# A change to a kernel

A Trainium2 kernel in raw Bass. Each change is traced through the code before it is run; then its result is given, and at the end why.

## The inputs

From the reference program:

~~~python
kernel_name = 'mk_adj_ffn_d1_adj_r2_523c96'
~~~

The reference program's inputs, by name, type and shape:

~~~text
x: float32 [4096, 512]
adj: float32 [4096, 4096]
L0_gnn_key: float32 [4096, 512]
L0_gnn_value: float32 [4096, 512]
L0_gnn_Wq: float32 [512, 512]
L0_gnn_bq: float32 [512]
L0_gnn_Wk: float32 [512, 512]
L0_gnn_bk: float32 [512]
L0_gnn_Wv: float32 [512, 512]
L0_gnn_bv: float32 [512]
L0_gnn_Wm: float32 [512, 512]
L0_gnn_bm: float32 [512]
L0_ffn_Wg: float32 [512, 8]
L0_ffn_bg: float32 [8]
L0_ffn_We: float32 [8, 512, 512]
L0_ffn_be: float32 [8, 512]
~~~

## The kernel

This version passes the check below. Parts that the changes do not touch are left out, as marked.

~~~python
from contextlib import ExitStack
import concourse.bass as bass
from concourse import mybir
F32 = mybir.dt.float32
F16 = mybir.dt.float16
U32 = mybir.dt.uint32
ALU = mybir.AluOpType
ACT = mybir.ActivationFunctionType
AX_X = mybir.AxisListType.X
P = 128
NEG = -1e9
THRESHOLD = 1e-5
EPS = 1e-5
WS = 16.0
def graph_attention_moe_kernel(nc, x, adj, keyT, valueT, Wq, bq, Wk, bk, Wv, bv, WmT, bm, Wg, bg, WeT, be, outs):
    N, D = x.shape
    E = WeT.shape[0]
    KC = D // P
    T = N // P
    GT = D // P
# ... lines 21 to 23 left out
    C = N // CW
    MT = CW // P
    HALVES = len(outs)
    TH = T // HALVES
    NH = N // HALVES
    REGION = TH + 1
    DUMMY = E * REGION
    BLOCKS = (2 * NH + E * (P - 1)) // P
    SEQ = HALVES * BLOCKS
    LEAD, PAIRS = 29, 10
    OF_HALF = [0] * LEAD + [1] * LEAD + [0, 1] * PAIRS
    AHEAD = 2
    TOKS = 16
# ... lines 37 to 47 stand in the diff
    assert E * 2 == TH and E == C and CW == D
    PRIMED = 16
    SS = WS * float(N) ** 0.5
    assert D == 512 and GW == 512 and SS == 1024.0
    WORK = 17922
    ctx = ExitStack()
    with ctx:
        def sb(name, shape, dt):
            return ctx.enter_context(nc.sbuf_tensor(name, shape, dt))
        def sem(name):
            return ctx.enter_context(nc.semaphore(name))
        key_region = sb("key_region", [P, 2 * KC * N], F16)
        val_region = sb("val_region", [P, 2 * T * D], F16)
# ... lines 61 to 65 left out
        raw = val_region[:, 0:8 * KC * D].bitcast(F32).rearrange("p (w k d) -> p w k d", w=4, k=KC)
        wq_raw, wk_raw, wv_raw, wmT_raw = (raw[:, i] for i in range(4))
        w_split = val_region[:, 8 * KC * D:16 * KC * D].rearrange("p (w h k d) -> p w h k d", w=4, h=2, k=KC)
        wq, wk, wv, wmT = (w_split[:, i] for i in range(4))
        taken = [0]
        def carve(words):
            at = taken[0]
            taken[0] += words
            assert taken[0] <= WORK, taken
            return work[:, at:at + words]
        foldA = carve(KC * D).bitcast(F16).rearrange("p (h k d) -> p h k d", h=2, k=KC)
        foldV = carve(KC * D).bitcast(F16).rearrange("p (h k d) -> p h k d", h=2, k=KC)
        key_in = carve(KC * GW).rearrange("p (k n) -> p k n", k=KC)
        val_in = carve(KC * GW).rearrange("p (k n) -> p k n", k=KC)
        x_in = carve(GT * D).rearrange("p (t d) -> p t d", t=GT)
        vT = carve(KC * GW).bitcast(F16).rearrange("p (h k n) -> p h k n", h=2, k=KC)
        xnT = carve(KC * GW).bitcast(F16).rearrange("p (h k n) -> p h k n", h=2, k=KC)
        r_junk = carve(D)
        q_out = carve(KC * GW).bitcast(F16).rearrange("p (t h k n) -> p t h k n", t=GT, h=2, k=KC)
        g_row = carve(D)
# ... lines 86 to 95 left out
        prob = carve(2 * CW).rearrange("p (b n) -> p b n", b=2)
        q_in = carve(KC * P).bitcast(F16).rearrange("p (h k n) -> p h k n", h=2, k=KC)
        row_split = carve(D).bitcast(F16)
        row_hi_part, row_lo_part = row_split[:, 0:D], row_split[:, D:2 * D]
        ynT = carve(KC * P).bitcast(F16).rearrange("p (f n) -> p f n", f=2 * KC)
        x_res = carve(D)
        x1_out = carve(D)
        row_buf = carve(ROW)
        yn, row_id, row_gate = row_buf[:, 0:D], row_buf[:, D:D + 1], row_buf[:, D + 1:D + 2]
        q1_words = carve(KC * P)
        q_in1 = q1_words.bitcast(F16).rearrange("p (h k n) -> p h k n", h=2, k=KC)
        we_stage = q1_words[:, 0:WP]
        we_halves = q1_words[:, WP:2 * WP].bitcast(F16).rearrange("p (h o) -> p h o", h=2)
# ... lines 109 to 114 stand in the diff
        tokT = carve(YB * KC * P).bitcast(F16).rearrange("p (b h k n) -> p b h k n", b=YB, h=2, k=KC)
        y_tmp = carve(2 * D).rearrange("p (b d) -> p b d", b=2)
        assert taken[0] <= 12288
        moe_words = val_region[:, :].bitcast(F32)
        y_out = moe_words[:, 0:RING * D].rearrange("p (b d) -> p b d", b=RING)
        tok_in = [work[:, at:at + ROW] for at in range(12288, 12288 + YB * ROW, ROW)]
        tok_in += [moe_words[:, at:at + ROW] for at in range(RING * D, RING * D + (TOKS - YB) * ROW, ROW)]
        row_last = moe_words[:, RING * D + (TOKS - YB) * ROW:RING * D + (TOKS - YB + 1) * ROW]
        assert len(tok_in) == TOKS and 12288 + YB * ROW <= 14848
        ident = sb("ident", [P, P], F32)
        ones = sb("ones", [P, P], F32)
        neg_half = sb("neg_half", [P, GT], F32)
        c_row = sb("c_row", [P, D], F32)
# ... lines 128 to 154 left out
        top_idx = sb("top_idx", [P, 8], U32)
        top_idx_f = sb("top_idx_f", [P, 8], F32)
        gap = sb("gap", [P, 1], F32)
        egap = sb("egap", [P, 1], F32)
        den = sb("den", [P, 1], F32)
        gate = sb("gate", [P, 2], F32)
        pick = sb("pick", [P, 2, E], F32)
        u_parts = pick[:, :, :].rearrange("p a e -> p (a e)")[:, 0:2 * KC + 2].rearrange("p (k h) -> p k h", h=2)
        picked = sb("picked", [P, E], F16)
        tri = sb("tri", [P, P], F32)
        tri_half = sb("tri_half", [P, P], F16)
        ones_half = sb("ones_half", [P, P], F16)
        row_ids = sb("row_ids", [P, TH], F32)
# ... lines 168 to 190 stand in the diff
        tok_gate = lambda b: tok_gates[:, b:b + 1]
        ps = ctx.enter_context(nc.psum_tensor("ps", [P, 8, 512], F32))
        tr_bank = lambda i: ps[:, i % 4, :]
        mm_bank = lambda i: ps[:, 4 + i % 4, :]
        s_bank = lambda c: ps[:, c % SB, :]
        o_bank = ps[:, 4, :]
        o_last = ps[:, 3, :]
        gate_bank = ps[:, 6, 0:2 * E]
        rank_bank = ps[:, 6, 32:32 + E]
        count_bank = ps[:, 6, 48:48 + E]
        y_bank = lambda b: ps[:, b, :]
        tokT_bank = lambda b: ps[:, 5 + 2 * b, :]
        q_dram = nc.dram_tensor("q_scratch", (T, P, 2 * KC * P), F16, kind="Internal").ap()
        slots = [nc.dram_tensor(f"slots{h}", ((DUMMY + 1) * P, ROW), F32, kind="Internal").ap() for h in range(HALVES)]
# ... lines 205 to 281 left out
        pads_ready = sem("pads_ready")
# ... lines 283 to 289 left out
        ynT_loaded = sem("ynT_loaded")
        wg_hi = sem("wg_hi")
        wg_lo = sem("wg_lo")
        halves_ready = sem("halves_ready")
        gate_mm = sem("gate_mm")
        gate_step = sem("gate_step")
        egap_done = sem("egap_done")
        pick_step = sem("pick_step")
        rank_mm = sem("rank_mm")
        slot_step = sem("slot_step")
        gate_put = sem("gate_put")
        slotted = sem("slotted")
# ... lines 302 to 307 stand in the diff
        tokT_mm = sem("tokT_mm")
        tokT_hi = sem("tokT_hi")
        tokT_lo = sem("tokT_lo")
        y_mm = sem("y_mm")
        y_biased = sem("y_biased")
        y_scaled = sem("y_scaled")
        y_added = [sem(f"y_added{b}") for b in range(RING)]
        is0 = lambda g: isinstance(g, int) and g == 0
        isl = lambda g, n: isinstance(g, int) and g == n - 1
        class Step:
            def __init__(self, first):
                self.first, self.h = first, OF_HALF[first]
                self.at = OF_HALF[:first].count(self.h) + self.h * BLOCKS
                self.b2, self.bank, self.b8, self.b16 = first % 2, first % YB, first % RING, first % TOKS
            def count(self, back=0):
                return self.first - back + 1
            def uses(self, n, back=0):
                return (self.first - back) // n + 1
            def added(self, back):
                return self.uses(RING, back) * 16 + PRIMED
            def has(self, back):
                return self.first >= back
            def beside(self, back):
                return self.has(back) and OF_HALF[self.first - back] == self.h
# ... lines 332 to 337 left out
        def _(sp):
            for pairs, loaded in ((((wq_raw, Wq), (wk_raw, Wk)), wqk_loaded), (((wv_raw, Wv), (wmT_raw, WmT)), wvm_loaded)):
                for o in range(KC):
                    for dst, src in pairs:
                        sp.dma_start(dst[:, o, :], src[o * P:(o + 1) * P, :]).then_inc(loaded[o], 16)
# ... lines 343 to 348 left out
            def load_group(g):
                sp.dma_start(val_in, valueT_v[:, :, bass.ds(g * GW, GW)]).then_inc(val_loaded, 16)
                sp.dma_start(x_in, x_groups[:, bass.ds(g * GT, GT), :]).then_inc(x_loaded, 16)
                sp.dma_start(key_in, keyT_v[:, :, bass.ds(g * GW, GW)]).then_inc(key_loaded, 16)
            load_group(0)
            with sp.Fori(0, G - 1) as g:
                sp.wait_ge(val_lo, g + 1)
                sp.dma_start(val_in, valueT_v[:, :, bass.ds(g * GW + GW, GW)]).then_inc(val_loaded, 16)
                sp.wait_ge(xnT_mm, g * GT + GT)
                sp.wait_ge(r_done, g * GT + GT)
                sp.dma_start(x_in, x_groups[:, bass.ds(g * GT + GT, GT), :]).then_inc(x_loaded, 16)
                sp.wait_ge(key_lo, g + 1)
                sp.dma_start(key_in, keyT_v[:, :, bass.ds(g * GW + GW, GW)]).then_inc(key_loaded, 16)
                sp.wait_ge(proj_lo, g * 8 + 8)
                sp.dma_start(q_dram[bass.ds(g * GT, GT)].rearrange("t p f -> p t f"),
# ... lines 364 to 378 left out
            def residual_io(t, h):
# ... lines 380 to 382 left out
                sp.dma_start(out_tiles[h][t - h * TH], x1_out).then_inc(x1_stored, 16)
# ... lines 384 to 420 left out
            def pad_regions(h):
                sp.wait_ge(tables_done, h + 1)
                for e in range(E):
                    at = sp.value_load(pad_at[0:1, h, e:e + 1], min_val=0, max_val=(DUMMY - 1) * P)
                    sp.dma_start(slots[h][bass.ds(at, P), :], pad_row[:, :]).then_inc(padded[h], 16)
# ... lines 426 to 430 left out
            with sp.Fori(2, TH + 2) as t:
                attend_io(t, 0)
            attend_io(TH + 2, 1)
            pad_regions(0)
            with sp.Fori(TH + 3, T - 1) as t:
# ... lines 436 to 444 left out
            def load_block(st):
                if st.has(TOKS):
                    sp.wait_ge(tokT_mm, st.count(TOKS))
                    sp.wait_ge(tok_meta, st.count(TOKS))
                at = sp.value_load(tab_row[0:1, bass.ds(st.at, 1)], min_val=0, max_val=DUMMY * P)
                sp.dma_start(tok_in[st.b16], slots[st.h][bass.ds(at, P), :]).then_inc(tok_loaded[st.b16], 16)
# ... lines 451 to 454 left out
            for b in range(RING):
                sp.wait_ge(y_added[b], PRIMED)
            sp.wait_ge(slotted, 32 * TH)
# ... lines 458 to 460 left out
            sp.wait_ge(tables_done, 1)
# ... lines 462 to 468 left out
            sp.dma_start(out_tiles[1][TH - 1], x1_out).then_inc(x1_stored, 16)
# ... lines 470 to 498 left out
            for b in range(RING):
                sp.wait_ge(y_added[b], 16 * len(range(b, SEQ, RING)) + PRIMED)
        @block.gpsimd
        def _(pool):
            nc.gpsimd.memset(ident[:, :], 0.0).then_inc(ident_step, 1)
            pool.wait_ge(ident_step, 1)
            nc.gpsimd.affine_select(out=ident[:, :], in_=ident[:, :], compare_op=ALU.not_equal, fill=1.0, base=0,
                                    pattern=[[-1, P]], channel_multiplier=1).then_inc(consts_ready, 1)
            for e in range(E):
                last = nc.gpsimd.memset(iota_e[:, e:e + 1], float(e))
            last.then_inc(consts_ready, 1)
            nc.gpsimd.memset(neg_half[:, :], -0.5).then_inc(ident_step, 1)
            pool.wait_ge(ident_step, 2)
            nc.gpsimd.memset(tri[:, :], 1.0).then_inc(ident_step, 1)
            nc.gpsimd.memset(pad_row[:, :], 0.0).then_inc(ident_step, 1)
# ... lines 514 to 524 stand in the diff
                    part = slice(q * rows, (q + 1) * rows)
                    nc.gpsimd.dma_start(outs[h][NH + q * rows:NH + (q + 1) * rows, :], pad_row[part, 0:D]
                                        ).then_inc(y_added[8 * h + 2 * q], 16)
                    nc.gpsimd.dma_start(slots[h][DUMMY * P + q * rows:DUMMY * P + (q + 1) * rows, :], pad_row[part, :]
                                        ).then_inc(y_added[8 * h + 2 * q + 1], 16)
            with pool.Fori(0, G) as g:
                pool.wait_ge(var_done, g + 1)
                nc.gpsimd.tensor_tensor(rstd[:, :], var_eps[:, :], neg_half[:, :], ALU.pow).then_inc(rstd_done, 1)
            def settle():
                pool.sem_inc(wait_passed_pool, 1)
            def inverse_deviation(t):
                pool.wait_ge(yvar_done, t + 1)
                settle()
                nc.gpsimd.tensor_tensor(rstd[:, 0:1], var_eps[:, 0:1], neg_half[:, 0:1], ALU.pow).then_inc(yrstd_done, 1)
            def scatter_row(t, h, i):
# ... lines 540 to 546 left out
                nc.gpsimd.tensor_copy(row[:, D + 1:D + 2], gates[:, i:i + 1]).then_inc(gate_put, 1)
                pool.wait_ge(gate_put, t * 2 + i + 1)
                settle()
                nc.gpsimd.indirect_dma_start(
                    out=slots[h], out_offset=bass.IndirectOffsetOnAxis(ap=where[:, i:i + 1], axis=0),
                    in_=row, in_offset=None).then_inc(slotted, 16)
            def scatter_rows(t, h):
                scatter_row(t, h, 0)
                scatter_row(t, h, 1)
            with pool.Fori(0, TH) as t:
                inverse_deviation(t)
                scatter_rows(t, 0)
            with pool.Fori(TH, T - 2) as t:
                inverse_deviation(t)
                scatter_rows(t, 1)
            inverse_deviation(T - 2)
            inverse_deviation(T - 1)
# ... lines 564 to 577 stand in the diff
                    in_=y_out[:, st.b8, :], in_offset=None, compute_op=ALU.add).then_inc(y_added[st.b8], 16)
            for b in range(RING):
# ... lines 580 to 586 stand in the diff
                    scatter_row(T - 2, 1, int(st.first == 4))
# ... lines 588 to 594 stand in the diff
        def _(act):
            def split_weights(pairs, loaded):
                for o in range(KC):
                    act.wait_ge(loaded[o], 32)
                    for dst, src in pairs:
                        nc.scalar.activation(dst[:, 0, o, :], src[:, o, :], ACT.Copy, scale=WS).then_inc(w_hi, 1)
            split_weights(((wq, wq_raw), (wk, wk_raw)), wqk_loaded)
            split_weights(((wv, wv_raw), (wmT, wmT_raw)), wvm_loaded)
            for i in range(2 * KC):
                act.wait_ge(fold_mm, i + 1)
                dst = (foldA if i < KC else foldV)[:, 0, i % KC, :]
                nc.scalar.activation(dst, ps[:, i, :], ACT.Copy, scale=1.0 / WS).then_inc(fold_hi, 1)
            def split_values(g):
# ... lines 608 to 645 left out
            def exponent(t, c):
# ... lines 647 to 650 left out
                nc.scalar.activation(prob[:, c % 2, :], w[:, c * CW:(c + 1) * CW], ACT.Exp,
                                     bias=exp_bias[:, :], scale=1.0 / SS,
                                     accum_out=sum_part[:, c:c + 1]).then_inc(exp_done, 1)
                if not is0(t):
                    act.wait_ge(pT_loaded[c % PTR], (t - 1) * 16 * (C // PTR) + 16 * (c // PTR + 1))
                nc.scalar.activation(p_split[:, c, 0:CW], w[:, c * CW:(c + 1) * CW], ACT.Exp,
                                     bias=exp_bias[:, :], scale=1.0 / SS).then_inc(p_hi, 1)
# ... lines 658 to 669 left out
            def piece_high(i, q):
# ... lines 671 to 673 left out
                nc.scalar.activation(we_halves[:, 0, :], we_stage, ACT.Copy, scale=WS).then_inc(piece_hi, 1)
# ... lines 675 to 678 left out
            def load_bias(e):
                nc.scalar.dma_start(be_all[:, e, :], be[e:e + 1, :].to_broadcast([P, D])).then_inc(we_loaded[e], 16)
# ... lines 681 to 725 left out
            def split_rows(t):
# ... lines 727 to 729 left out
                nc.scalar.activation(row_hi_part, row_last[:, 0:D] if isl(t, T) else yn, ACT.Copy).then_inc(row_hi, 1)
# ... lines 731 to 735 left out
            with act.Fori(3, TH + 2) as t:
                attend(t, True, True, True)
            attend(TH + 2, True, stores=True)
            with act.Fori(TH + 3, T - 1) as t:
# ... lines 740 to 750 left out
            def block_hi(st):
                act.wait_ge(tokT_mm, st.count())
                if st.has(YB):
# ... lines 754 to 756 left out
            def block_gate(st):
                act.wait_ge(y_biased, st.count())
                if st.has(RING):
                    act.wait_ge(y_added[st.b8], st.added(RING))
                nc.scalar.activation(y_out[:, st.b8, :], y_tmp[:, st.b2, :], ACT.Copy,
                                     scale=tok_gate(st.b16)).then_inc(y_scaled, 1)
# ... lines 763 to 784 left out
        def _(dve):
# ... lines 786 to 789 left out
            def split_weights(pairs, first):
                for o in range(KC):
                    for i, (dst, src) in enumerate(pairs):
                        dve.wait_ge(w_hi, first + 2 * o + i + 1)
                        nc.vector.scalar_tensor_tensor(dst[:, 1, o, :], src[:, o, :], WS, dst[:, 0, o, :],
                                                       ALU.mult, ALU.subtract).then_inc(w_lo, 1)
# ... lines 796 to 798 left out
            nc.vector.tensor_scalar(bm_row, bm_row, WS * WS, None, ALU.mult)
            for col in (bk_col, bv_col, bq_col):
                last = nc.vector.tensor_scalar(col[:, :], col[:, :], WS, None, ALU.mult)
            last.then_inc(b_scaled, 1)
            dve.wait_ge(b_scaled, 1)
            for wide, col in ((bk_wide, bk_col), (bv_wide, bv_col)):
                for k in range(KC):
                    nc.vector.tensor_scalar(wide[:, 0, k, :], ones[:, :], col[:, k:k + 1], None, ALU.mult)
            nc.vector.tensor_copy(bq_split[:, :, 0], bq_col[:, :]).then_inc(b_hi, 1)
            dve.wait_ge(b_hi, 1)
            for wide, col in ((bk_wide, bk_col), (bv_wide, bv_col)):
                for k in range(KC):
                    nc.vector.scalar_tensor_tensor(wide[:, 1, k, :], ones[:, :], col[:, k:k + 1], wide[:, 0, k, :],
                                                   ALU.mult, ALU.subtract)
            nc.vector.tensor_tensor(bq_split[:, :, 1], bq_col[:, :], bq_split[:, :, 0], ALU.subtract).then_inc(bias_cols_wide, 1)
            nc.vector.tensor_scalar(wg_split[:, :, 0:E], wg[:, :, :], WS, None, ALU.mult).then_inc(wg_hi, 1)
            nc.vector.memset(ones_half[:, :], 1.0)
            dve.wait_ge(wg_hi, 1)
            nc.vector.scalar_tensor_tensor(wg_split[:, :, E:2 * E], wg[:, :, :], WS, wg_split[:, :, 0:E],
                                           ALU.mult, ALU.subtract).then_inc(wg_lo, 1)
            def split_values(g):
                dve.wait_ge(val_hi, g + 1)
                nc.vector.tensor_tensor(vT[:, 1], val_in, vT[:, 0], ALU.subtract).then_inc(val_lo, 1)
            for i in range(2 * KC):
                dve.wait_ge(fold_hi, i + 1)
                f = foldA if i < KC else foldV
                nc.vector.scalar_tensor_tensor(f[:, 1, i % KC, :], ps[:, i, :], 1.0 / WS, f[:, 0, i % KC, :],
                                               ALU.mult, ALU.subtract).then_inc(fold_out, 1)
            split_values(0)
            def bias_rows():
                dve.wait_ge(fold_mm, 2 * KC + 1)
                nc.vector.tensor_scalar(g_row, ps[:, 0, :], 1.0 / WS, None, ALU.mult).then_inc(fold_out, 1)
                dve.wait_ge(fold_mm, 2 * KC + 2)
                nc.vector.tensor_scalar(c_row[:, :], ps[:, 1, :], 1.0 / (WS * WS), None, ALU.mult).then_inc(fold_out, 1)
                dve.wait_ge(fold_mm, 2 * KC + 3)
                nc.vector.tensor_scalar(u_parts, ps[:, 2, 0:2 * KC + 2].rearrange("p (k h) -> p k h", h=2), 1.0 / WS, None,
                                        ALU.mult).then_inc(u_read, 1)
                dve.wait_ge(u_read, 1)
                nc.vector.reduce_sum(uc[:, :], u_parts, AX_X).then_inc(fold_out, 1)
                dve.wait_ge(fold_out, 2 * KC + 3)
            def spread(g):
# ... lines 840 to 849 left out
                nc.vector.tensor_scalar(var_eps[:, :], moments[:, :, 1], EPS, None, ALU.add).then_inc(var_done, 1)
            def normalize(g):
                dve.wait_ge(rstd_done, g + 1)
                for s in range(GT):
                    nc.vector.tensor_scalar(x_in[:, s, :], x_in[:, s, :], moments[:, s, 0:1], rstd[:, s:s + 1],
                                            ALU.subtract, ALU.mult).then_inc(xn_done, 1)
            def project(g, last=False):
                def turned(s):
                    dve.wait_ge(xnT_hi, g * GT + s + 1)
                    nc.vector.tensor_tensor(xnT[:, 1, :, s * P:(s + 1) * P],
                                            tr_bank(s).rearrange("p (k n) -> p k n", k=KC),
                                            xnT[:, 0, :, s * P:(s + 1) * P], ALU.subtract).then_inc(xnT_lo, 1)
                def key_bias(s):
# ... lines 863 to 866 left out
                    nc.vector.tensor_tensor_reduce(out=r_junk, in0=x_in[:, s, :], in1=g_row, scale=1.0,
                                                   scalar=c0[:, :], op0=ALU.mult, op1=ALU.add,
                                                   accum_out=r_tmp[:, s:s + 1]).then_inc(r_done, 1)
                for s in range(GT):
                    dve.wait_ge(proj_hi, g * 8 + s + 1)
                    nc.vector.tensor_tensor(v[:, 1, g * GT + s, :], mm_bank(s), v[:, 0, g * GT + s, :],
                                            ALU.subtract).then_inc(proj_lo, 1)
# ... lines 874 to 878 left out
                nc.vector.tensor_copy(r_all[:, bass.ds(g * GT, GT)], r_tmp[:, :]).then_inc(r_kept, 1)
                for j in range(KC):
                    dve.wait_ge(proj_hi, g * 8 + 4 + j + 1)
                    nc.vector.scalar_tensor_tensor(q_out[:, :, 1, j, :],
                                                   mm_bank(j).rearrange("p (t n) -> p t n", t=GT),
                                                   u_col[:, j:j + 1], q_out[:, :, 0, j, :],
                                                   ALU.add, ALU.subtract).then_inc(proj_lo, 1)
                    if j == 0 and not last:
                        split_values(g + 1)
                    if j == (0 if last else 1):
                        dve.wait_ge(key_hi, g + 1)
                        nc.vector.tensor_tensor(kT[:, g, 1], key_in,
                                                kT[:, g, 0], ALU.subtract).then_inc(key_lo, 1)
# ... lines 892 to 903 left out
            def row_consts(t):
                nc.vector.tensor_copy(r_cur[:, :], r_all[:, bass.ds(t, 1)]).then_inc(rcur_done, 1)
                dve.wait_ge(rcur_done, t + 1)
            def times_adj(t, c):
                dve.wait_ge(s_mm, t * C + c + 1)
                dve.wait_ge(adj_loaded[c % ADJ], t * 16 * (C // ADJ) + 16 * (c // ADJ + 1))
                nc.vector.scalar_tensor_tensor(s_adj[:, c % 2, :], s_bank(c), r_cur[:, :], adj_in[:, c % ADJ, :],
                                               ALU.add, ALU.mult).then_inc(s_read, 1)
            def mask(t, c):
                dve.wait_ge(abs_done, t * C + c + 1)
                masked = w[:, c * CW:(c + 1) * CW]
                nc.vector.tensor_scalar(masked, masked, THRESHOLD * SS, NEG * SS, ALU.is_lt, ALU.mult).then_inc(mask_done, 1)
                dve.wait_ge(mask_done, t * C + c + 1)
                settle()
                nc.vector.tensor_tensor_reduce(out=masked, in0=s_adj[:, c % 2, :], in1=masked, scale=1.0, scalar=-3.0e38,
                                               op0=ALU.add, op1=ALU.max,
                                               accum_out=max_part[:, c:c + 1]).then_inc(w_done, 1)
            def softmax_bias(t):
                dve.wait_ge(w_done, t * C + C)
                nc.vector.reduce_max(row_max[:, :], max_part[:, :], AX_X).then_inc(max_done, 1)
                dve.wait_ge(max_done, t + 1)
                nc.vector.tensor_scalar(exp_bias[:, :], row_max[:, :], -1.0 / SS, None, ALU.mult).then_inc(bias_done, 1)
            def low_half(t, c):
                dve.wait_ge(p_hi, t * C + c + 1)
                nc.vector.tensor_tensor(p_split[:, c, CW:2 * CW], prob[:, c % 2, :], p_split[:, c, 0:CW],
                                        ALU.subtract).then_inc(p_lo, 1)
            def inverse_sum(t):
                dve.wait_ge(exp_done, t * C + C)
                nc.vector.reduce_sum(row_sum[:, :], sum_part[:, :], AX_X).then_inc(sum_done, 1)
                dve.wait_ge(sum_done, t + 1)
                nc.vector.tensor_scalar(row_sum_ws[:, :], row_sum[:, :], WS, None, ALU.mult).then_inc(sum_ws_done, 1)
# ... lines 935 to 937 left out
                nc.vector.tensor_tensor(x_res, x_res, c_row[:, :], ALU.add).then_inc(xc_done, 1)
            def residual(t):
# ... lines 940 to 944 left out
                nc.vector.scalar_tensor_tensor(x1_out, o_last if isl(t, T) else o_bank, inv_sum[:, :], x_res, ALU.mult,
                                               ALU.add).then_inc(x1_done, 1)
# ... lines 947 to 952 left out
            def route_stats(t):
# ... lines 954 to 959 left out
                nc.vector.tensor_scalar(var_eps[:, 0:1], moments[:, 0, 1:2], EPS, None, ALU.add).then_inc(yvar_done, 1)
            def route_rows(t):
# ... lines 962 to 964 left out
                nc.vector.tensor_scalar(row_last[:, 0:D] if isl(t, T) else yn, x1_out, moments[:, 0, 0:1], rstd[:, 0:1],
                                        ALU.subtract, ALU.mult).then_inc(yn_done, 1)
            def route_low(t, h):
                dve.wait_ge(row_hi, t + 1)
                last = isl(t, T)
                nc.vector.tensor_copy(row_last[:, D:D + 1] if last else row_id, row_ids[:, bass.ds(t - h * TH, 1)])
                nc.vector.tensor_tensor(row_lo_part, row_last[:, 0:D] if last else yn, row_hi_part,
                                        ALU.subtract).then_inc(row_lo, 1)
            def stepper(done, t, per_tile, first=0):
                n = [first]
                def step(ins):
                    n[0] += 1
                    ins.then_inc(done, 1)
                    dve.wait_ge(done, t * per_tile + n[0])
                return step
            def route_top2(t):
                step = stepper(gate_step, t, GATE_STEPS)
                dve.wait_ge(gate_mm, t + 1)
                step(nc.vector.scalar_tensor_tensor(logits_hi[:, :], gate_bank[:, 0:E], 1.0 / WS, bg_all[:, :],
                                                    ALU.mult, ALU.add))
                settle()
                step(nc.vector.scalar_tensor_tensor(logits[:, :], gate_bank[:, E:2 * E], 1.0 / WS, logits_hi[:, :],
                                                    ALU.mult, ALU.add))
                settle()
                step(nc.vector.max(top8[:, :], logits[:, :]))
                settle()
                step(nc.vector.max_index(top_idx[:, :], top8[:, :], logits[:, :]))
                step(nc.vector.tensor_copy(top_idx_f[:, :], top_idx[:, :]))
                step(nc.vector.tensor_tensor(gap[:, :], top8[:, 1:2], top8[:, 0:1], ALU.subtract))
            def route_gates(t):
                gates = gate_last if isl(t, T) else gate
                step = stepper(gate_step, t, GATE_STEPS, 6)
                dve.wait_ge(egap_done, t + 1)
                step(nc.vector.tensor_scalar(den[:, :], egap[:, :], 1.0, None, ALU.add))
                step(nc.vector.reciprocal(gates[:, 0:1], den[:, :]))
                step(nc.vector.tensor_tensor(gates[:, 1:2], gates[:, 0:1], egap[:, :], ALU.mult))
                step = stepper(pick_step, t, PICK_STEPS)
# ... lines 1002 to 1008 stand in the diff
                for i in range(2):
                    step(nc.vector.tensor_tensor_reduce(out=slot_junk[:, :], in0=pick[:, i, :], in1=slot_of[:, :],
# ... lines 1011 to 1024 stand in the diff
                    nc.vector.memset(blocks_f[i][:, 0:Z], 0.0)
                step(nc.vector.tensor_copy(blocks_f[0][:, Z:], blocks_u[:, :]))
                nc.vector.tensor_scalar(region_gap[:, :], blocks_f[0][:, Z:], -1.0, float(REGION), ALU.mult, ALU.add)
            def sum_blocks(h):
                step = stepper(tables_step, h, TABLE_STEPS, 4)
                for i, back in enumerate((1, 2, 4)):
# ... lines 1031 to 1072 stand in the diff
                nc.vector.tensor_copy(next_slot[:, :], region_start[:, :]).then_inc(slots_reset, 1)
                dve.wait_ge(slots_reset, h + 1)
            def piece_low(i, q):
                dve.wait_ge(piece_hi, i * PIECES + q + 1)
                nc.vector.scalar_tensor_tensor(we_halves[:, 1, :], we_stage, WS, we_halves[:, 0, :],
                                               ALU.mult, ALU.subtract).then_inc(piece_lo, 1)
            def attend(t, h=None, counts=False):
                splits = h == 0
                last = isl(t, T)
                for c in range(3):
                    low_half(t - 1, c)
                row_consts(t)
                times_adj(t, 0)
# ... lines 1086 to 1110 left out
                mask(t, 4)
                if splits:
                    piece_low(t - 2, 1)
                if counts:
                    dve.wait_ge(piece_stored, 16 * PIECES * 2 * E)
                    sum_blocks(0)
                times_adj(t, 5)
                mask(t, 5)
                if counts:
                    spread_blocks(0)
                times_adj(t, 6)
                mask(t, 6)
                if splits:
# ... lines 1124 to 1129 stand in the diff
                    route_gates(t - 2)
                times_adj(t, 7)
                mask(t, 7)
                softmax_bias(t)
# ... lines 1134 to 1142 stand in the diff
                attend(t, 0)
            attend(TH + 2, 1, counts=True)
            with dve.Fori(TH + 3, T - 1) as t:
                attend(t, 1)
            attend(T - 1, 1)
            for c in range(5):
                low_half(T - 1, c)
                if c == 0:
# ... lines 1151 to 1157 stand in the diff
            route_rows(T - 2)
            low_half(T - 1, 6)
            route_low(T - 2, 1)
            low_half(T - 1, 7)
            inverse_sum(T - 1)
            def block_lo(st):
                dve.wait_ge(tok_loaded[st.b16], st.uses(TOKS) * 16)
                if st.has(TOKS):
                    dve.wait_ge(y_added[st.b8], st.added(TOKS))
                nc.vector.tensor_copy(tok_id(st.b16), tok_in[st.b16][:, D:D + 1])
                nc.vector.tensor_copy(tok_gate(st.b16), tok_in[st.b16][:, D + 1:D + 2]).then_inc(tok_meta, 1)
                dve.wait_ge(tokT_hi, st.count())
                nc.vector.tensor_tensor(tokT[:, st.bank, 1], tokT_bank(st.b2).rearrange("p (k n) -> p k n", k=KC),
                                        tokT[:, st.bank, 0], ALU.subtract).then_inc(tokT_lo, 1)
            def block_bias(st):
                e = dve.value_load(tab_expert[0:1, bass.ds(st.at, 1)], min_val=0, max_val=E - 1)
                dve.wait_ge(y_mm, st.count())
                if st.has(2):
                    dve.wait_ge(y_scaled, st.count(2))
                nc.vector.scalar_tensor_tensor(y_tmp[:, st.b2, :], y_bank(st.bank), 1.0 / WS, be_all[:, e, :],
                                               ALU.mult, ALU.add).then_inc(y_biased, 1)
            for st in lead[:AHEAD]:
                block_lo(st)
            residual(T - 1)
            route_stats(T - 1)
            dve.wait_ge(tables_done, 1)
            for st in lead:
                block_lo(st.ahead())
                if st.first == 0:
                    route_rows(T - 1)
                block_bias(st)
                if st.first == 0:
                    route_low(T - 1, 1)
                if st.first == 1:
                    route_top2(T - 2)
# ... lines 1193 to 1205 stand in the diff
                if st.first == 14:
# ... lines 1207 to 1212 stand in the diff
                    block_lo(st.ahead())
                block_bias(st)
        @block.tensor
        def _(pe):
            def product(bank, pairs):
                n = len(pairs)
                for k, (st, mv) in enumerate(pairs):
                    nc.tensor.matmul(bank, st[0], mv[0], start=(k == 0), stop=False)
                    nc.tensor.matmul(bank, st[0], mv[1], start=False, stop=False)
                    last = nc.tensor.matmul(bank, st[1], mv[0], start=False, stop=(k == n - 1))
                return last
            def exact(bank, pairs):
                n = len(pairs)
                for k, (st, mv) in enumerate(pairs):
# ... lines 1227 to 1375 left out
            def turn_block(st):
                pe.wait_ge(tok_loaded[st.b16], st.uses(TOKS) * 16)
                if st.has(2):
# ... lines 1379 to 1383 left out
            def multiply_block(st):
                e = pe.value_load(tab_expert[0:1, bass.ds(st.at, 1)], min_val=0, max_val=E - 1)
                pe.wait_ge(we_ready, e + 1)
                pe.wait_ge(tokT_lo, st.count())
                if st.has(YB):
# ... lines 1389 to 1396 left out
            pe.wait_ge(tables_done, 1)
# ... lines 1398 to 1410 left out
            pe.wait_ge(tables_done, 2)
# ... lines 1412 to 1440 left out
~~~

## The check

Each version is built for the chip and then run in the instruction-level simulator with its race detector on. The run must end, and the outputs must be finite and agree with the reference within bounds. A version can fail by a data race, a semaphore race, a deadlock, NaN or inf, wrong values, a read of memory that it has not written, or a refusal by the build. The simulator fills memory that was never written with NaN and refuses most reads of bytes that still belong to an earlier tile.

## Change 1, to the kernel above

~~~diff
--- before.py
+++ after.py
@@ -37,11 +37,11 @@
     ROW = D + 2
     RING = 16
     YB = 4
-    BEHIND = 4
+    BEHIND = 3
     ADJ, PTR, SB, LAG = 4, 4, 4, 2
     GATE_STEPS, PICK_STEPS, SLOT_STEPS = 9, 2, 5
     TURNS_AFTER = ((), (0, 1), (2, 3), ())
-    TABLE_STEPS = 16
+    TABLE_STEPS = 25
     assert TOKS % RING == 0 and len(OF_HALF) == SEQ and LEAD + PAIRS == BLOCKS and (T % HALVES) == 0
     PIECES = 4
     WP = D // 2
@@ -109,6 +109,8 @@
         behind = q1_words[0:1, 0:BLOCKS * E].rearrange("p (b e) -> p b e", b=BLOCKS)
         k_real = q1_words[0:1, BLOCKS * E:BLOCKS * E + BLOCKS]
         is_spare = q1_words[0:1, BLOCKS * E + BLOCKS:BLOCKS * E + 2 * BLOCKS]
+        later = q1_words[:, 0:P]
+        passed = q1_words[:, P:P + 2 * E].rearrange("p (i e) -> p i e", i=2)
         assert BLOCKS * (E + 2) <= KC * P
         taken[0] = 0
         be_all = carve(E * D).rearrange("p (e d) -> p e d", e=E)
@@ -168,23 +170,27 @@
         pad_row = sb("pad_row", [P, ROW], F32)
         region_start = sb("region_start", [P, E], F32)
         next_slot = sb("next_slot", [P, E], F32)
+        slots_after = tri[:, :].rearrange("p (t e) -> p t e", t=TH)
         slot_of = sb("slot_of", [P, E], F32)
         slot_junk = sb("slot_junk", [P, E], F32)
         slots_f = sb("slots_f", [P, 2], F32)
         slots_u = sb("slots_u", [P, 2], U32)
         gate_last = sb("gate_last", [P, 2], F32)
         slots_last = sb("slots_last", [P, 2], U32)
-        blocks_u = sb("blocks_u", [1, E], U32)
-        blocks_f = [sb(f"blocks_f{i}", [1, E + E // 2], F32) for i in range(2)]
-        region_gap = sb("region_gap", [1, E], F32)
-        nd = sb("nd", [1, 1], F32)
+        blocks_u = sb("blocks_u", [P, E], U32)
+        blocks_f = [sb(f"blocks_f{i}", [P, E + E // 2], F32) for i in range(2)]
+        region_gap = sb("region_gap", [P, E], F32)
+        nd = sb("nd", [P, 1], F32)
         iota_k = sb("iota_k", [1, BLOCKS], F32)
+        block_no = sb("block_no", [P, 2], F32)
         tab_f = sb("tab_f", [1, 2, BLOCKS], F32)
         pad_at = sb("pad_at", [1, HALVES, E], U32)
-        run_start = sb("run_start", [1, BLOCKS], F32)
         tab_row = sb("tab_row", [1, HALVES * BLOCKS], U32)
         tab_expert = sb("tab_expert", [1, HALVES * BLOCKS], U32)
-        tab_first = sb("tab_first", [1, HALVES * BLOCKS], U32)
+        overlaps = sb("overlaps", [P, HALVES], U32)
+        spans = sb("spans", [P, 7], F32)
+        at_k, at_ahead, x_k, x_ahead = (spans[:, i:i + 1] for i in range(4))
+        last_tile, first_tile, span = (spans[:, i:i + 1] for i in range(4, 7))
         tok_ids = sb("tok_ids", [P, TOKS], U32)
         tok_gates = sb("tok_gates", [P, TOKS], F32)
         tok_id = lambda b: tok_ids[:, b:b + 1]
@@ -302,6 +308,7 @@
         tables_step = sem("tables_step")
         slots_reset = sem("slots_reset")
         tables_done = sem("tables_done")
+        overlaps_done = sem("overlaps_done")
         padded = [sem(f"padded{h}") for h in range(HALVES)]
         tok_loaded = [sem(f"tok_loaded{b}") for b in range(TOKS)]
         tok_meta = sem("tok_meta")
@@ -514,11 +521,11 @@
             pool.wait_ge(ident_step, 4)
             nc.gpsimd.affine_select(out=tri[:, :], in_=tri[:, :], compare_op=ALU.is_gt, fill=0.0, base=0,
                                     pattern=[[1, P]], channel_multiplier=-1).then_inc(pads_ready, 1)
-            for dst, step, n, base, per_row in ((pad_row[:, D:D + 1], 0, 1, NH, 1), (row_ids[:, :], P, TH, 0, 1),
+            for dst, step, n, base, per_row in ((pad_row[:, D:D + 1], 0, 1, NH, 1), (block_no[:, :], -2, 2, 0, 1), (row_ids[:, :], P, TH, 0, 1),
                                                 (iota_k[:, :], 1, BLOCKS, 0, 0), (region_start[:, :], REGION * P, E, 0, 0)):
                 nc.gpsimd.iota(dst, pattern=[[step, n]], base=base, channel_multiplier=per_row,
                                allow_small_or_imprecise_dtypes=True).then_inc(pads_ready, 1)
-            pool.wait_ge(pads_ready, 5)
+            pool.wait_ge(pads_ready, 6)
             for h in range(HALVES):
                 for q in range(4):
                     rows = P // 4
@@ -564,14 +571,15 @@
             def add_block(st):
                 pool.wait_ge(y_scaled, st.count())
                 settle()
-                if st.has(1):
-                    first = pool.value_load(tab_first[0:1, bass.ds(st.at, 1)], min_val=0, max_val=16)
+                if any(st.beside(back) for back in range(1, BEHIND)):
+                    k = st.at - st.h * BLOCKS
+                    overlap = pool.value_load(overlaps[k:k + 1, st.h:st.h + 1], min_val=0, max_val=16)
                 if st.has(BEHIND):
                     pool.wait_ge(y_added[(st.first - BEHIND) % RING], st.added(BEHIND))
                     settle()
                 for back in range(1, BEHIND):
                     if st.beside(back):
-                        pool.wait_ge(y_added[(st.first - back) % RING], first + (st.added(back) - 16))
+                        pool.wait_ge(y_added[(st.first - back) % RING], overlap + (st.added(back) - 16))
                         settle()
                 nc.gpsimd.indirect_dma_start(
                     out=outs[st.h], out_offset=bass.IndirectOffsetOnAxis(ap=tok_id(st.b16), axis=0),
@@ -580,7 +588,7 @@
                 pool.wait_ge(y_added[b], PRIMED)
                 settle()
             pool.wait_ge(x1_stored, 16 * TH)
-            pool.wait_ge(tables_done, 1)
+            pool.wait_ge(overlaps_done, 1)
             for st in lead:
                 add_block(st)
                 if st.first in (3, 4):
@@ -588,7 +596,7 @@
                 if st.first in (6, 7):
                     scatter_row(T - 1, 1, int(st.first == 7))
             pool.wait_ge(x1_stored, 16 * T)
-            pool.wait_ge(tables_done, 2)
+            pool.wait_ge(overlaps_done, 2)
             for st in rest:
                 add_block(st)
         @block.scalar
@@ -1002,7 +1010,7 @@
                 nc.vector.tensor_scalar(pick[:, 0, :], iota_e[:, :], top_idx_f[:, 0:1], None, ALU.is_equal)
                 step(nc.vector.tensor_scalar(pick[:, 1, :], iota_e[:, :], top_idx_f[:, 1:2], None, ALU.is_equal))
                 step(nc.vector.tensor_tensor(picked[:, :], pick[:, 0, :], pick[:, 1, :], ALU.add))
-            def route_slots(t):
+            def route_slots(t, h):
                 step = stepper(slot_step, t, SLOT_STEPS)
                 dve.wait_ge(rank_mm, t + 1)
                 step(nc.vector.tensor_tensor(slot_of[:, :], rank_bank, next_slot[:, :], ALU.add))
@@ -1011,14 +1019,16 @@
                                                         scale=1.0, scalar=0.0, op0=ALU.mult, op1=ALU.add,
                                                         accum_out=slots_f[:, i:i + 1]))
                 step(nc.vector.tensor_tensor(next_slot[:, :], count_bank, next_slot[:, :], ALU.add))
+                nc.vector.tensor_copy(slots_after[:, bass.ds(t - h * TH, 1), :],
+                                      next_slot[:, :].rearrange("p (a e) -> p a e", a=1))
                 step(nc.vector.tensor_copy((slots_last if isl(t, T) else slots_u)[:, :], slots_f[:, :]))
             Z = E // 2
             row0 = slice(0, 1)
             def count_blocks(h):
                 step = stepper(tables_step, h, TABLE_STEPS)
                 nc.vector.tensor_copy(pad_at[row0, h, :], next_slot[row0, :])
-                step(nc.vector.scalar_tensor_tensor(blocks_u[:, :], next_slot[row0, :], float(P - 1),
-                                                    region_start[row0, :], ALU.add, ALU.subtract))
+                step(nc.vector.scalar_tensor_tensor(blocks_u[:, :], next_slot[:, :], float(P - 1),
+                                                    region_start[:, :], ALU.add, ALU.subtract))
                 step(nc.vector.tensor_scalar(blocks_u[:, :], blocks_u[:, :], 7, None, ALU.logical_shift_right))
                 step(nc.vector.tensor_scalar(blocks_u[:, :], blocks_u[:, :], 1, None, ALU.max))
                 for i in range(2):
@@ -1031,42 +1041,57 @@
                     src, dst = blocks_f[i % 2], blocks_f[(i + 1) % 2]
                     step(nc.vector.tensor_tensor(dst[:, Z:], src[:, Z:], src[:, Z - back:Z - back + E], ALU.add))
                 if h:
-                    spare = nd[:, 0:1]
-                    step(nc.vector.tensor_scalar(spare, blocks_f[1][:, Z + E - 1:Z + E], -1.0, float(BLOCKS), ALU.mult, ALU.add))
-                    nc.vector.tensor_scalar(k_real[:, :], iota_k[:, :], spare, None, ALU.subtract)
-                    step(nc.vector.tensor_scalar(blocks_f[0][:, Z:], blocks_f[1][:, Z:], spare, None, ALU.add))
+                    step(nc.vector.tensor_scalar(nd[:, :], blocks_f[1][:, Z + E - 1:Z + E], -1.0, float(BLOCKS), ALU.mult, ALU.add))
+                    nc.vector.tensor_scalar(k_real[:, :], iota_k[:, :], nd[row0, :], None, ALU.subtract)
+                    nc.vector.tensor_scalar(spans[:, 2:4], block_no[:, :], nd[:, :], None, ALU.subtract)
+                    step(nc.vector.tensor_scalar(blocks_f[0][:, Z:], blocks_f[1][:, Z:], nd[:, :], None, ALU.add))
+                else:
+                    nc.vector.tensor_copy(spans[:, 2:4], block_no[:, :])
             def spread_blocks(h):
                 step = stepper(tables_step, h, TABLE_STEPS, 9 if h else 7)
                 ends, k_of = (blocks_f[0], k_real) if h else (blocks_f[1], iota_k)
                 per_step = lambda row: row.rearrange("p (a e) -> p a e", a=1).to_broadcast([1, BLOCKS, E])
                 step(nc.vector.tensor_tensor(behind[:, :, :],
                                              iota_k[:, :].rearrange("p (b a) -> p b a", a=1).to_broadcast([1, BLOCKS, E]),
-                                             per_step(ends[:, Z:]), ALU.is_ge))
+                                             per_step(ends[row0, Z:]), ALU.is_ge))
                 step(nc.vector.reduce_sum(tab_f[:, 1, :], behind[:, :, :], AX_X))
-                step(nc.vector.tensor_tensor(behind[:, :, :], behind[:, :, :], per_step(region_gap[:, :]), ALU.mult))
+                step(nc.vector.tensor_tensor(behind[:, :, :], behind[:, :, :], per_step(region_gap[row0, :]), ALU.mult))
                 step(nc.vector.reduce_sum(tab_f[:, 0, :], behind[:, :, :], AX_X))
                 step(nc.vector.tensor_tensor(tab_f[:, 0, :], tab_f[:, 0, :], k_of[:, :], ALU.add))
             def mark_blocks(h):
                 step = stepper(tables_step, h, TABLE_STEPS, 14 if h else 12)
                 if h:
                     step(nc.vector.tensor_scalar(is_spare[:, :], tab_f[:, 0, :], 0.0, None, ALU.is_lt))
-                    step(nc.vector.tensor_scalar(tab_f[:, 0, :], tab_f[:, 0, :], 0.0, None, ALU.max))
-                else:
-                    step(nc.vector.tensor_scalar(is_spare[:, :], tab_f[:, 1, :], float(E), None, ALU.is_ge))
-                    step(nc.vector.tensor_scalar(tab_f[:, 0, :], tab_f[:, 0, :], float(DUMMY), None, ALU.min))
-                nc.vector.memset(run_start[:, 0:1], 0.0)
-                step(nc.vector.tensor_tensor(run_start[:, 1:], tab_f[:, 1, 1:], tab_f[:, 1, 0:BLOCKS - 1], ALU.not_equal))
-                if h:
-                    step(nc.vector.tensor_tensor(run_start[:, 1:], run_start[:, 1:], is_spare[:, 0:BLOCKS - 1], ALU.max))
-                    step(nc.vector.scalar_tensor_tensor(tab_f[:, 0, :], is_spare[:, :], float(DUMMY), tab_f[:, 0, :],
+                    step(nc.vector.scalar_tensor_tensor(tab_f[:, 0, :], is_spare[:, :], float(DUMMY + BLOCKS), tab_f[:, 0, :],
                                                         ALU.mult, ALU.add))
-                else:
-                    step(nc.vector.tensor_tensor(run_start[:, 1:], run_start[:, 1:], is_spare[:, 1:], ALU.max))
+                step(nc.vector.tensor_scalar(tab_f[:, 0, :], tab_f[:, 0, :], float(DUMMY), None, ALU.min))
                 of_half = slice(h * BLOCKS, (h + 1) * BLOCKS)
                 nc.vector.tensor_scalar(tab_row[:, of_half], tab_f[:, 0, :], float(P), None, ALU.mult)
-                nc.vector.tensor_scalar(tab_first[:, of_half], run_start[:, :], 16.0, None, ALU.mult)
                 nc.vector.tensor_scalar(tab_expert[:, of_half], tab_f[:, 1, :], float(E - 1), None, ALU.min
                                         ).then_inc(tables_done, 1)
+            def span_blocks(h):
+                step = stepper(tables_step, h, TABLE_STEPS, 17 if h else 13)
+                for i, x in enumerate((x_k, x_ahead)):
+                    last = nc.vector.tensor_scalar(passed[:, i, :], blocks_f[1][:, Z:], x, None, ALU.is_le)
+                step(last)
+                for i, at in enumerate((at_k, at_ahead)):
+                    step(nc.vector.tensor_tensor_reduce(out=slot_junk[:, :], in0=passed[:, i, :], in1=region_gap[:, :],
+                                                        scale=1.0, scalar=0.0, op0=ALU.mult, op1=ALU.add, accum_out=at))
+                for x, at in ((x_k, at_k), (x_ahead, at_ahead)):
+                    last = nc.vector.tensor_scalar(at, at, x, float(P), ALU.add, ALU.mult)
+                step(last)
+                step(nc.vector.tensor_scalar(at_k, at_k, float(P - 1), None, ALU.add))
+                for at, tile in ((at_k, last_tile), (at_ahead, first_tile)):
+                    step(nc.vector.tensor_scalar(later, slots_after.rearrange("p t e -> p (t e)"), at, None, ALU.is_le))
+                    step(nc.vector.reduce_sum(tile, later, AX_X))
+                step(nc.vector.tensor_tensor(span, last_tile, first_tile, ALU.subtract))
+                step(nc.vector.tensor_scalar(span, span, float(TH), None, ALU.is_ge))
+                if h:
+                    step(nc.vector.scalar_tensor_tensor(span, at_k, 0.0, span, ALU.is_lt, ALU.max))
+                else:
+                    step(nc.vector.scalar_tensor_tensor(span, last_tile, float(TH * E), span, ALU.is_ge, ALU.max))
+                nc.vector.tensor_scalar(overlaps[:, h:h + 1], span, 16.0, None, ALU.mult
+                                        ).then_inc(overlaps_done, 1)
             def first_slots(h):
                 if h:
                     dve.wait_ge(tables_done, h)
@@ -1124,6 +1149,7 @@
                     piece_low(t - 2, 2)
                 if counts:
                     mark_blocks(0)
+                    span_blocks(0)
                     first_slots(1)
                 if h is not None and not last:
                     route_top2(t - 2)
@@ -1134,9 +1160,9 @@
                 if splits:
                     piece_low(t - 2, 3)
                 if h is not None and not last:
-                    route_slots(t - 2)
+                    route_slots(t - 2, h)
             attend(1)
-            dve.wait_ge(pads_ready, 5)
+            dve.wait_ge(pads_ready, 6)
             nc.vector.tensor_copy(tri_half[:, :], tri[:, :]).then_inc(halves_ready, 1)
             first_slots(0)
             with dve.Fori(2, TH + 2) as t:
@@ -1151,7 +1177,7 @@
                     route_top2(T - 3)
                 if c == 2:
                     route_gates(T - 3)
-            route_slots(T - 3)
+            route_slots(T - 3, 1)
             residual(T - 2)
             route_stats(T - 2)
             low_half(T - 1, 5)
@@ -1193,13 +1219,13 @@
                 if st.first == 2:
                     route_gates(T - 2)
                 if st.first == 5:
-                    route_slots(T - 2)
+                    route_slots(T - 2, 1)
                 if st.first == 8:
                     route_top2(T - 1)
                 if st.first == 9:
                     route_gates(T - 1)
                 if st.first == 12:
-                    route_slots(T - 1)
+                    route_slots(T - 1, 1)
                     count_blocks(1)
                 if st.first == 13:
                     sum_blocks(1)
@@ -1207,6 +1233,8 @@
                     spread_blocks(1)
                 if st.first == 15:
                     mark_blocks(1)
+                if st.first == 16:
+                    span_blocks(1)
             dve.wait_ge(tables_done, 2)
             for st in rest:
                 if st.first + AHEAD < SEQ:
~~~

### Trace

1. The hunks in order.
- Constants: `BEHIND` 4 to 3, `TABLE_STEPS` 16 to 25.
- `later` and `passed`: all-partition views of `q1_words`, words 0:128 and 128:144.
- Tensors: `slots_after` aliases `tri`; `blocks_u`, `blocks_f`, `region_gap`, `nd` grow to P partitions; `run_start` and `tab_first` go; `block_no`, `overlaps`, `spans` come.
- Semaphore `overlaps_done` added.
- Pool constants: one more iota, `pads_ready` target 5 to 6.
- `add_block`: the register comes from `overlaps[k, h]`; Pool's table waits become `overlaps_done` 1 and 2.
- `route_slots(t, h)`: copies `next_slot` into `slots_after`.
- `count_blocks`, `sum_blocks`, `spread_blocks`: work on all partitions.
- `mark_blocks`: run starts dropped, spare handling rewritten.
- `span_blocks`: new.
- Call sites: `span_blocks(0)` under `counts`, `span_blocks(1)` at step 16, the `h` arguments, the DVE `pads_ready` wait.

2. Sizes. Masks run c=0..7, so C=8=E, N=4096, T=32, TH=16, NH=2048. REGION=17, DUMMY=136, BLOCKS=(4096+1016)//128=39=29+10. `slots_after` needs 16*8=128 words, the width of `tri`. New tensors take 8+8+28 bytes per partition, while the two removed ones held 156+312. Widening a one-partition tensor costs nothing, since its bytes were reserved on every partition. Space shrinks.

3. Step counts on `tables_step`. Half 0: count 3+1=4, sum 3 gives 7, spread 5 gives 12, mark 1 (the `min`) gives 13. Span: `step(last)` 14, two reduces 16, `step(last)` 17, the +127 gives 18, two tile pairs 22, subtract 23, is_ge 24, max 25. That equals `TABLE_STEPS`. Half 1 starts at 25: sum 4+3+2=9, spread 14, mark 17, span from 17 to 29. The first arguments (7/9, 12/14, 13/17) match. `SLOT_STEPS` stays 5, because the new copy carries no increment.

4. `pads_ready`: one affine_select plus five iotas makes 6. Both printed waits say 6. Waits in omitted lines cannot be read. `block_no` with pattern [-2,2] and multiplier 1 holds p and p-2.

5. Does writing `slots_after` destroy a live `tri`? `tensor_copy(tri_half, tri)` follows the wait for 6, and the first route comes in `attend(2,0)`, behind many waited DVE steps. No printed line reads `tri` later. In `route_slots`, the copy follows the waited `next_slot` step and precedes another waited step, so `next_slot` cannot be overwritten under it. Index `t-h*TH`: tile 0 gives 0, tile 15 gives 15, tile 16 with h=1 gives 0, tile 31 gives 15. Tile 16 overwrites row 0 in `attend(TH+2)` after chunk 7, whereas `span_blocks(0)` stands before chunk 7 and waits each reader of the array. All 128 words are written before each use.

6. Do `later` and `passed` hit live data in `q1_words`? Half 0 is preceded by `dve.wait_ge(piece_stored, 16 * PIECES * 2 * E)`, so the staging use is over. `behind` occupies words 0:312 of partition 0, and its readers in spread are stepped before span. `is_spare` (351:390) lies outside. The new writes come after `tables_done`: could a load into `q_in1` keyed on that semaphore collide? No printed line loads `q_in1` then; the loads are in omitted code, and the staging use already shares these words on tiles 0..15. For half 1, the old table code used the same words at steps 13 to 15, with all MoE buffers live. Those buffers end below 12288 and 14848 in `work`.

7. Same-engine hazards, since the Trainium skill's Vector engine page says the DRAIN does not make a read-after-write safe. `spans[:, 2:4]` is unstepped, but stepped DVE instructions with waits follow before `passed` reads it. The pair of `passed` writes ends in `step(last)`; each reduction, each `later` write and the `span` chain is waited. `region_gap` is read long after. The final `overlaps` write increments its own semaphore.

8. Operands. The new vector operands are SBUF fp32 with [P,1] fp32 pointer scalars, and `nd[row0, :]` matches the one-partition `k_real`. The pointer-plus-immediate pair in `(at + x) * P` fits the scalar rules. `overlaps[k:k+1, ...]` starts at partition k up to 38, read by a register load rather than by engine lanes; the Trainium skill gives no start restriction for such a load. A small uncertainty remains.

9. Is `at` right? `blocks_f[1]` holds inclusive ends after shifts 1,2,4 (0 to 1, 1 to 0, 0 to 1) and is not overwritten in half 1, where shifted ends go to `blocks_f[0]`. With e ends passed, gaps sum to e*17-ends, so at=(e*17+x-ends)*128, the block's first slot. Adding 127 gives its last. Counting `slots_after <= at` gives 16e plus the tile number: earlier experts end by (17e'+16)*128, below region e; later ones begin above. `next_slot` is a whole [P,E] tile with `region_start` equal on every row, so row k computes block k.

10. Does the span test miss a collision between k and k-1 or k-2? Take k in expert e, k-2 in e-1, last tile 5, first tile 9: the difference is 12, and tokens are disjoint. Last 9, first 9 gives 16, so Pool waits. A k-1 still in e-1 starts no earlier than k-2, and one in e shares no token. Two experts apart gives at least 2*16-16=16, a wait. An empty expert has first tile 16, but the block after it belongs to another expert and the one beyond sees a gap of two.

11. Padding rows target the same NH+p rows. A padded last block has last tile 16, hence span at least 16 against anything in e-1: wait. Spare blocks in half 0 have `last_tile` 128, so the extra term waits. In half 1, spare x is at most -1, so at_k+127 is at most -1 and `is_lt` waits. Real block 0 of half 1 after spares has first 0: if padded its last is 16, wait; if full it touches no padding row.

12. `add_block`. The unconditional wait covers back 3, and Pool's program order covers earlier ones: step s-1 already waited for s-4. First trips: step 0 has no load, step 1 loads row 1, whose ahead is -1 with first tile 0; expert 1 gives at least 16. Step 29 (half 1, k=0) has no block beside it, so neither load nor use occurs. In the alternating tail only back 2, block k-1, is beside. With overlap 0 the threshold is one use lower, already met.

13. Rewritten spares in `mark_blocks`: half 1 spare value is at least -39, plus 136+39 is at least 136, then min 136. Real rows stay below 136. Half 0 spares are 136+(k-total), clipped likewise. Experts are clipped to 7, and half 1 spares give 0.

14. Hang or table race? Pool waits `overlaps_done` 1 from `attend(TH+2)` and 2 after the lead steps. DVE reaches `span_blocks(1)` at lead step 16 after tile 31's slots at step 12; the lead adds need only value 1. The half 1 write touches another column than the one Pool reads.

15. Weighing: counts, bounds and overlap logic close. The riskiest new access is `later` over words 0:128 of `q1_words` on all partitions after `tables_done`, closed for staging by the `piece_stored` wait and otherwise resting on no visible `q_in1` load; the register load from partition k comes next. The forecast is a pass.

Verdict before the run: it passes the check (chance of passing: 80 in 100).

### Result

The version passed the check. It also gave the right result on a Trainium2 chip.

## Why change 1 passed

A near version failed with a data race:

~~~text
RaceCondition: Single-core race (core 0)
READ(out_1) without proper synchronization with prior op WRITE(out_1) that updates y_added13 to 48, but this READ only waited on y_added13 >= 32. Both are SDMA packets (numbered per (queue, engine) ring, over the whole run, in the order their producers registered them): prior is packet #109 on SWDGE queue 0 (qPoolDynamic) engine 0; current is packet #110 on SWDGE queue 0 (qPoolDynamic) engine 0: same ring (engine 0), but no packet from #109 up to (not including) #110 carries DMB, and a bit on the later packet itself orders nothing before it. Remedy: DMB on the earlier packet (or one between th [cut]
[cut]
~~~

From that version to this one:

~~~diff
--- before.py
+++ after.py
@@ -42,5 +42,5 @@
     GATE_STEPS, PICK_STEPS, SLOT_STEPS = 9, 2, 5
     TURNS_AFTER = ((), (0, 1), (2, 3), ())
-    TABLE_STEPS = 23
+    TABLE_STEPS = 25
     assert TOKS % RING == 0 and len(OF_HALF) == SEQ and LEAD + PAIRS == BLOCKS and (T % HALVES) == 0
     PIECES = 4
@@ -1086,5 +1086,10 @@
                     step(nc.vector.reduce_sum(tile, later, AX_X))
                 step(nc.vector.tensor_tensor(span, last_tile, first_tile, ALU.subtract))
-                nc.vector.tensor_scalar(overlaps[:, h:h + 1], span, float(TH), 16.0, ALU.is_ge, ALU.mult
+                step(nc.vector.tensor_scalar(span, span, float(TH), None, ALU.is_ge))
+                if h:
+                    step(nc.vector.scalar_tensor_tensor(span, at_k, 0.0, span, ALU.is_lt, ALU.max))
+                else:
+                    step(nc.vector.scalar_tensor_tensor(span, last_tile, float(TH * E), span, ALU.is_ge, ALU.max))
+                nc.vector.tensor_scalar(overlaps[:, h:h + 1], span, 16.0, None, ALU.mult
                                         ).then_inc(overlaps_done, 1)
             def first_slots(h):
~~~

The easiest place to break is a pair of neighbouring spare blocks. They hold no tokens, so comparing tiles sees no overlap, yet all of them read `slots` rows at `DUMMY * P` and accumulate into the same padding rows.

In half 1 the spares come first. There x is at most -1, so no end is passed and `at_k` plus 127 is at most -1. Both tile counts are 0 and the span is 0, below `TH` = 16.

The near version stopped at that test, so `overlap` was 0. Its message fits: `y_added13` reaches 48 at step 29, the second use of slot 13 on top of `PRIMED`, and step 29 is block 0 of half 1. A later step waited for 0 + (48 - 16) = 32. The message does not name the later step. Only steps 30 and 31 come after step 29 and test slot 13 at that threshold. For half 1 the repair changes the flag only where `at_k` is negative, so the later step is a spare block, and block 0 before it is one too.

`span, at_k, 0.0, span, ALU.is_lt, ALU.max` now sets the flag, and the wait becomes 48. For half 0 the `last_tile` term against `TH * E` = 128 does the same. The kernel before the change put `is_spare` into `run_start`.

The rule comes from the message and from the DMA page: two DMAs on one ring are not ordered, and an accumulate beside another access of the same bytes must wait for the earlier DMA's semaphore. The near version on a chip: not run.

The trace in hindsight. The forecast was right. Step 11 decided it: it names `is_lt` and the 128 test as what makes spare blocks wait, which is exactly what the near version lacked.

Step 10 is false in "the one beyond sees a gap of two". The second block after an empty expert's block may lie in the very next expert, a gap of one. The difference is then that block's last tile. It is safe because the empty block holds only padding, and a padded second block has last tile 16.

Step 12 is false in "only back 2, block k-1, is beside" for step 58: steps 57 and 56 are both half 1, so none is beside.

Step 1 is false in listing `spread_blocks` among the functions that work on all partitions: it now slices `row0` from the widened tensors and still works on partition 0 alone. Step 8 is false in "The new vector operands are SBUF fp32": `overlaps` is U32, as the removed `tab_first` was.

The result settles the register load from partition k. Step 6 rested partly on left-out loads into `q_in1`; the pass shows no harm there.

To carry over. When a data-dependent wait replaces a coarser one, run the new test on blocks that carry no data but share rows, here the spare and padded blocks, at both ends of the sequence.
